# A change to a kernel

A Trainium2 kernel in raw Bass. Each change is traced through the code before it is run; then its result is given, and at the end why.

## The inputs

From the reference program:

~~~python
kernel_name = 'mk_dlrm_tower_d1_rec_r8_2b502e'
~~~

The reference program's inputs, by name, type and shape:

~~~text
r_dense_features: float32 [512, 128]
ids: int32 [512, 26]
tbl_0: float32 [12500, 128]
tbl_1: float32 [12500, 128]
tbl_2: float32 [1000, 128]
tbl_3: float32 [125000, 128]
tbl_4: float32 [1250, 128]
tbl_5: float32 [12500, 128]
tbl_6: float32 [1250, 128]
tbl_7: float32 [12500, 128]
tbl_8: float32 [1250, 128]
tbl_9: float32 [12500, 128]
tbl_10: float32 [1000, 128]
tbl_11: float32 [12500, 128]
tbl_12: float32 [1000, 128]
tbl_13: float32 [1000, 128]
tbl_14: float32 [1250, 128]
tbl_15: float32 [1000, 128]
tbl_16: float32 [1000, 128]
tbl_17: float32 [12500, 128]
tbl_18: float32 [1250, 128]
tbl_19: float32 [12500, 128]
tbl_20: float32 [1250, 128]
tbl_21: float32 [1250, 128]
tbl_22: float32 [1250, 128]
tbl_23: float32 [1250, 128]
tbl_24: float32 [1000, 128]
tbl_25: float32 [1000, 128]
W_top1: float32 [607, 512]
b_top1: float32 [512]
W_top2: float32 [512, 256]
b_top2: float32 [256]
W_top3: float32 [256, 1]
~~~

## The kernel

This version passes the check below.

~~~python
from contextlib import ExitStack
import numpy as np
import concourse.bass as bass
from concourse import mybir
F32 = mybir.dt.float32
F32R = mybir.dt.float32r
I16 = mybir.dt.int16
I32 = mybir.dt.int32
ALU = mybir.AluOpType
ACT = mybir.ActivationFunctionType
P = 128
BATCH = 512
D = 128
TABLES = 26
SLOTS = TABLES + 1
SLOT_PITCH = 32
HID1, HID2 = 512, 256
TILES = BATCH // P
RESIDENT = 11
GATHERED = TABLES - RESIDENT
FIRST_SLOT = 1 + RESIDENT
GROUPS = [(0, 4), (4, 4), (8, 4), (12, 3)]
NG = len(GROUPS)
T_BANKS = 3
PAIRS = [tuple(range(r, min(r + 2, RESIDENT))) for r in range(0, RESIDENT, 2)]
RAW_PAIRS = 3
SPLIT_PAIRS = 2
MASKS = 6
PIECE = 4
AHEAD = 3
ON_ACT = [0, 1, 1, 1, 1, 0]
QUADS = 4
MATMULS = P // QUADS
HALF = (SLOTS - 1) // 2
ROW_PITCH = 40
K_ROWS = 9
K_PAIRS = K_ROWS * HALF
K_TILES = SLOTS // K_ROWS
SPREAD = 2
WARM_UP, WARM_KEEP = 6, 10
B1, B2, W3, ROW_ID = 0, HID1 // P, HID1 // P + HID2 // P, HID1 // P + 2 * (HID2 // P)
W1D, W1P, W2, W_END = 0, 2 * HID1, (2 + K_TILES) * HID1, (2 + K_TILES) * HID1 + (HID1 // P) * HID2
def build(nc, dense_t, ids, spread_ids, pair_ids, other_ids, resident, gathered, weights, out):
    n_rows = [a.shape[1] // (len(p) * D) for a, p in zip(resident, PAIRS) for _ in p]
    kinds = sorted(set(n_rows))
    row_id = {n: ROW_ID + sum(kinds[:i]) for i, n in enumerate(kinds)}
    most = max(n_rows)
    first_step = [sum(n_rows[p[0]] for p in PAIRS[:b]) for b in range(len(PAIRS) + 1)]
    pieces = n_rows[0] // PIECE
    assert n_rows[0] == n_rows[1] == pieces * PIECE
    def made_on_dve(b, k):
        return first_step[b] + k + 1 - sum(ON_ACT[:b + 1])
    with ExitStack() as ctx:
        def sb(name, shape, dt=F32):
            return ctx.enter_context(nc.sbuf_tensor(name, shape, dt))
        def sem(name):
            return ctx.enter_context(nc.semaphore(name))
        ids_sb = sb("ids_sb", [P, ids.shape[1]], I32)
        col_sb = ids_sb[:, TILES * GATHERED:].bitcast(F32)
        emb = sb("emb", [P, 2 * GATHERED, D])
        ident = sb("ident", [P, P])
        table = sb("table", [P, RAW_PAIRS, 2 * most * D])
        high = sb("high", [P, SPLIT_PAIRS, 2 * most * D], F32R)
        low = sb("low", [P, SPLIT_PAIRS, 2 * most * D], F32R)
        ids_h = sb("ids_h", [P, RESIDENT, BATCH], I16)
        id_rows = sb("id_rows", [SPREAD, BATCH], I16)
        id_exact = sb("id_exact", [SPREAD, BATCH], F32R)
        row_of = sb("row_of", [SPREAD, SPREAD, P], F32R)
        mask = sb("mask", [P, MASKS, 2, BATCH], F32R)
        apart = sb("apart", [P, 2, BATCH], I16)
        known = sb("known", [D, 1 + RESIDENT, BATCH])
        xT = sb("xT", [D, MATMULS, QUADS, SLOT_PITCH])
        inter_s = sb("inter_s", [P, SLOTS * (ROW_PITCH + 1) + 1])
        pairs_s = sb("pairs_s", [P, K_TILES, K_PAIRS])
        pairs = sb("pairs", [P, K_TILES, P])
        w_sb = sb("w_sb", [P, W_END])
        w1_sum = sb("w1_sum", [P, HID1])
        h1 = sb("h1", [P, HID1 // P, P])
        h2 = sb("h2", [P, HID2 // P, P])
        table_load = sb("table_load", [1, 2])
        y_row = sb("y_row", [1, BATCH])
        prod = ctx.enter_context(nc.psum_tensor("prod", [P, MATMULS, SLOT_PITCH], F32))
        half_bank = [prod[:, h * MATMULS // 2:(h + 1) * MATMULS // 2, :].rearrange("p j g -> p (j g)")
                     for h in range(2)]
        bank = [ctx.enter_context(nc.psum_tensor(f"bank{i}", [P, 512], F32)) for i in range(6)]
        l1_bank = [bank[0], bank[1]]
        pt_bank = [bank[2], half_bank[0], half_bank[1]]
        l2_bank = bank[2]
        y_bank = bank[2]
        t_bank = [bank[3], bank[4], bank[5]]
        id_bank = l1_bank
        look_banks = [l1_bank, half_bank] * 3
        s_ids = sem("s_ids")
        s_warm = sem("s_warm")
        s_spread_ids = sem("s_spread_ids")
        s_pair_ids = sem("s_pair_ids")
        s_other_ids = sem("s_other_ids")
        s_id_exact = sem("s_id_exact")
        s_spread = sem("s_spread")
        s_ids_h = sem("s_ids_h")
        s_ids_h_dve = sem("s_ids_h_dve")
        s_piece = [sem(f"s_piece{i}") for i in range(2 * pieces)]
        s_table = {b: sem(f"s_table{b}") for b in range(1, len(PAIRS))}
        s_dense = sem("s_dense")
        s_w = sem("s_w")
        s_gather = [[sem(f"s_gather{i}_{g}") for g in range(NG)] for i in range(2)]
        s_first = sem("s_first")
        s_zero = sem("s_zero")
        s_ident = sem("s_ident")
        s_w1sum = sem("s_w1sum")
        s_mask = sem("s_mask")
        s_apart = sem("s_apart")
        s_mask_act = sem("s_mask_act")
        s_used = sem("s_used")
        s_high_piece = sem("s_high_piece")
        s_low_piece = sem("s_low_piece")
        s_high = sem("s_high")
        s_low = sem("s_low")
        s_known = sem("s_known")
        s_ready = sem("s_ready")
        s_kept_last = sem("s_kept_last")
        s_tr = sem("s_tr")
        s_pack = [sem(f"s_pack{g}") for g in range(NG)]
        s_prod = sem("s_prod")
        s_blk = sem("s_blk")
        s_wrap = sem("s_wrap")
        s_pick = [sem(f"s_pick{k}") for k in range(K_TILES)]
        s_ptr = sem("s_ptr")
        s_pair = [sem(f"s_pair{k}") for k in range(K_TILES)]
        s_l1 = sem("s_l1")
        s_h1_act = sem("s_h1_act")
        s_h1_dve = sem("s_h1_dve")
        s_l2 = sem("s_l2")
        s_h2 = sem("s_h2")
        s_l3 = sem("s_l3")
        s_y = sem("s_y")
        s_out = sem("s_out")
        blocks = inter_s[:, 0:SLOTS * ROW_PITCH].rearrange("s (g f) -> s g f", f=ROW_PITCH)
        def part_of(part, slots, r):
            n = n_rows[r] * D
            return part[:, r // 2 % slots, r % 2 * n:(r % 2 + 1) * n]
        def raw(r):
            return part_of(table, RAW_PAIRS, r)
        def split(part, r):
            return part_of(part, SPLIT_PAIRS, r)
        def piece(part, i):
            n = PIECE * D
            return part(i % 2)[:, i // 2 * n:(i // 2 + 1) * n]
        def raw_piece(i):
            n = PIECE * D
            first = (i % 2 * n_rows[0] + i // 2 * PIECE) * D
            return resident[0][:, first:first + n]
        warm = high[:, 1, 0:P].bitcast(F32)
        def looked(r):
            return look_banks[r // 2][r % 2][:, 0:BATCH]
        def made(step):
            return mask[:, step % MASKS, :, :]
        def partners(k):
            first = (ROW_PITCH + 1) * K_ROWS * k + 1
            rows = inter_s[:, first:first + K_ROWS * (ROW_PITCH + 1)]
            return rows.rearrange("s (g f) -> s g f", g=K_ROWS)[:, :, 0:HALF]
        def picked(k):
            return pairs_s[:, k, :].rearrange("s (g f) -> s g f", g=K_ROWS)
        def slots(first, n):
            return xT[:, :, :, first:first + n].rearrange("d j q f -> d q j f")
        def group_bank(g):
            return t_bank[g % T_BANKS]
        def pack(t, g):
            first, n = GROUPS[g]
            return (slots(FIRST_SLOT + first, n),
                    group_bank(g)[:, 0:n * P].rearrange("d (f q j) -> d q j f", f=n, q=QUADS))
        def pack_known(t, first, n):
            return (slots(first, n), known[:, first:first + n, t * P:(t + 1) * P].rearrange(
                "d f (q j) -> d q j f", q=QUADS))
        def pack_looked(r):
            return (slots(1 + r, 1), looked(r)[:, 0:P].rearrange("d (f q j) -> d q j f", f=1, q=QUADS))
        def keep_looked(r):
            return known[:, 1 + r, :], looked(r)
        def rows(t, c):
            return emb[:, t % 2 * GATHERED + c, :]
        def w1_pairs(k):
            return w_sb[0:K_PAIRS, W1P + k * HID1:W1P + (k + 1) * HID1]
        block = ctx.enter_context(nc.Block())
        @block.sync
        def _(sp):
            sp.dma_start(ids_sb[:], ids).then_inc(s_ids, 16)
            for i in range(2 * pieces):
                sp.dma_start(piece(raw, i), raw_piece(i)).then_inc(s_piece[i], 16)
            for b in range(1, len(PAIRS)):
                if b == RAW_PAIRS:
                    sp.dma_start(known[:, 0, :], dense_t).then_inc(s_dense, 16)
                    sp.wait_ge(s_low_piece, 2 * pieces)
                elif b > RAW_PAIRS:
                    sp.wait_ge(s_low, 2 * (b - RAW_PAIRS))
                sp.dma_start(table[:, b % RAW_PAIRS, 0:resident[b].shape[1]], resident[b]).then_inc(s_table[b], 16)
                if b == 1:
                    sp.dma_start(ids_h[:, 2:4, :], pair_ids.partition_broadcast(P)).then_inc(s_pair_ids, 16)
                if b == 2:
                    sp.dma_start(ids_h[:, 4:, :], other_ids.partition_broadcast(P)).then_inc(s_other_ids, 16)
                if b == RAW_PAIRS:
                    sp.dma_start(w_sb[:], weights).then_inc(s_w, 16)
            sp.wait_ge(s_y, 1 + TILES)
            sp.dma_start(out.rearrange("b o -> o b"), y_row[:]).then_inc(s_out, 16)
            sp.wait_ge(s_out, 16)
        @block.gpsimd
        def _(pool):
            nc.gpsimd.memset(ident[:], 0.0).then_inc(s_zero, 1)
            pool.wait_ge(s_zero, 1)
            nc.gpsimd.affine_select(out=ident[:], in_=ident[:], compare_op=ALU.not_equal, fill=1.0, base=0,
                                    pattern=[[-1, P]], channel_multiplier=1).then_inc(s_ident, 1)
            pool.wait_ge(s_ids, 16)
            def hold(t, i):
                if (t, i) == (1, 0):
                    pool.wait_ge(s_used, first_step[2])
                if (t, i) == (1, 8):
                    pool.wait_ge(s_used, first_step[3] + 2)
                if (t, i) == (2, 0):
                    pool.wait_ge(s_used, first_step[4] + 3)
                if (t, i) == (2, 6):
                    pool.wait_ge(s_used, first_step[5] + 3)
                if (t, i) == (2, 10):
                    pool.wait_ge(s_prod, 1)
                if (t, i) == (3, 0):
                    pool.wait_ge(s_l1, 2)
                if (t, i) == (3, 4):
                    pool.wait_ge(s_prod, 2)
                if (t, i) == (3, 9):
                    pool.wait_ge(s_l1, 4)
                if (t, i) == (3, 13):
                    pool.wait_ge(s_prod, 3)
            for t in range(TILES):
                for g, (first, n) in enumerate(GROUPS):
                    if t >= 2:
                        pool.wait_ge(s_tr, NG * (t - 2) + g + 1)
                    for c in range(first, first + n):
                        hold(t, c)
                        i = t * GATHERED + c
                        nc.gpsimd.indirect_dma_start(
                            out=rows(t, c), out_offset=None, in_=gathered[c],
                            in_offset=bass.IndirectOffsetOnAxis(ap=ids_sb[:, i:i + 1], axis=0),
                        ).then_inc(s_gather[t % 2][g], 16)
        @block.tensor
        def _(pe):
            def upper(r, k):
                nc.tensor.matmul(looked(r), split(high, r)[:, k * D:(k + 1) * D], made(k)[:, r, :],
                                 start=(k == 0), stop=False)
            def lower(r, k):
                return nc.tensor.matmul(looked(r), split(low, r)[:, k * D:(k + 1) * D], made(k)[:, r, :],
                                        start=False, stop=(k == n_rows[r] - 1))
            def look_up_first():
                for i in range(pieces):
                    first = i * PIECE
                    ahead = range(first, first + (AHEAD if i == 0 else 1))
                    for r in PAIRS[0]:
                        pe.wait_ge(s_high_piece, 2 * i + r + 1)
                        for k in ahead:
                            if r == 0:
                                pe.wait_ge(s_mask, k + 1)
                            upper(r, k)
                    for r in PAIRS[0]:
                        pe.wait_ge(s_low_piece, 2 * i + r + 1)
                        for k in ahead:
                            mm = lower(r, k)
                            if r == 1:
                                mm.then_inc(s_used, 1)
                    for k in range(first + len(ahead), first + PIECE):
                        pe.wait_ge(s_mask, k + 1)
                        for r in PAIRS[0]:
                            upper(r, k)
                        for r in PAIRS[0]:
                            mm = lower(r, k)
                        mm.then_inc(s_used, 1)
            def look_up(b):
                n = n_rows[2 * b]
                for k in range(n):
                    step = first_step[b] + k
                    if k < ON_ACT[b]:
                        pe.wait_ge(s_mask_act, sum(ON_ACT[:b]) + k + 1)
                    else:
                        pe.wait_ge(s_mask, made_on_dve(b, k))
                    for part, s_part in ((high, s_high), (low, s_low)):
                        for r in PAIRS[b]:
                            if k == 0:
                                pe.wait_ge(s_part, r - 1)
                            mm = nc.tensor.matmul(looked(r), split(part, r)[:, k * D:(k + 1) * D],
                                                  made(step)[:, r % 2, :],
                                                  start=(k == 0 and part is high),
                                                  stop=(k == n - 1 and part is low))
                    mm.then_inc(s_used, 1)
            def turn(t, g):
                first, n = GROUPS[g]
                for i in range(n):
                    mm = nc.tensor.transpose(group_bank(g)[:, i * P:(i + 1) * P], rows(t, first + i), ident[:])
                mm.then_inc(s_tr, 1)
            def turn_first(g):
                if g >= T_BANKS:
                    pe.wait_ge(s_pack[g - T_BANKS], 1)
                pe.wait_ge(s_gather[0][g], 16 * GROUPS[g][1])
                turn(0, g)
            def turn_next(p, some):
                def bank_free(g):
                    if g >= T_BANKS:
                        pe.wait_ge(s_pack[g - T_BANKS], p + 1)
                with nc.tensor.If(p == 2):
                    for g in some:
                        bank_free(g)
                        pe.wait_ge(s_gather[0][g], 32 * GROUPS[g][1])
                        turn(2, g)
                with nc.tensor.Else():
                    with nc.tensor.If(p < TILES):
                        for g in some:
                            bank_free(g)
                            pe.wait_ge(s_gather[1][g], (p + 1) * (8 * GROUPS[g][1]))
                            turn(1, g)
            def layer1(n, weights, x, last):
                return nc.tensor.matmul(l1_bank[n // 2][:, (n % 2) * P:(n % 2 + 1) * P],
                                        weights[:, n * P:(n + 1) * P], x,
                                        start=(weights is w1_sum and n % 2 == 0), stop=last,
                                        skip_group_check=True)
            def turn_pairs(p, k):
                pe.wait_ge(s_pick[k], p)
                nc.tensor.transpose(pt_bank[k][0:K_PAIRS, 0:P], pairs_s[:, k, :], ident[:]).then_inc(s_ptr, 1)
            def dense_part(samples, some):
                for n in some:
                    layer1(n, w1_sum, known[:, 0, samples], False)
            def first_pairs(some):
                for n in some:
                    layer1(n, w1_pairs(0), pairs[0:K_PAIRS, 0, :], False)
            def keep_busy(n):
                for _ in range(n):
                    nc.tensor.matmul(half_bank[1][:, 0:P], warm, warm, start=True, stop=True)
            def spread():
                for r in range(SPREAD):
                    nc.tensor.matmul(id_bank[r][:], row_of[:, r, :], id_exact[:], start=True, stop=True
                                     ).then_inc(s_spread, 1)
            def result(p):
                pe.wait_ge(s_h2, p)
                for m in range(HID2 // P):
                    mm = nc.tensor.matmul(y_bank[0:1, 0:P], col_sb[:, W3 + m:W3 + m + 1],
                                          h2[:, m, :], start=(m == 0), stop=(m == HID2 // P - 1))
                mm.then_inc(s_l3, 1)
            pe.wait_ge(s_warm, 1)
            keep_busy(WARM_UP)
            pe.wait_ge(s_id_exact, 2)
            spread()
            keep_busy(WARM_KEEP)
            look_up_first()
            pe.wait_ge(s_ident, 1)
            for b in range(1, len(PAIRS)):
                if b <= NG:
                    turn_first(b - 1)
                if b >= 2:
                    pe.wait_ge(s_known, 2 * b - 2)
                look_up(b)
            with nc.tensor.Fori(1, TILES + 1) as p:
                pe.wait_ge(s_ready, 2 * p)
                for i in range(MATMULS):
                    for q in range(QUADS):
                        x = xT[:, i, q, 0:SLOTS]
                        mm = nc.tensor.matmul(prod[SLOT_PITCH * q:SLOT_PITCH * q + SLOTS, i, 0:SLOTS], x, x,
                                              start=True, stop=True)
                mm.then_inc(s_prod, 1)
                with nc.tensor.If(p > 1):
                    result(p - 1)
                turn_next(p, (0, 1))
                samples = bass.ds((p - 1) * P, P)
                dense_part(samples, (0, 1))
                pe.wait_ge(s_y, p)
                turn_pairs(p, 0)
                dense_part(samples, (2, 3))
                pe.wait_ge(s_pair[0], p)
                first_pairs((0, 1))
                turn_pairs(p, 1)
                turn_pairs(p, 2)
                first_pairs((2, 3))
                for n in range(HID1 // P):
                    for k in range(1, K_TILES):
                        if n == 0:
                            pe.wait_ge(s_pair[k], p)
                        mm = layer1(n, w1_pairs(k), pairs[0:K_PAIRS, k, :], k == K_TILES - 1)
                    if n % 2:
                        mm.then_inc(s_l1, 1)
                turn_next(p, (2, 3))
                for half in range(2):
                    pe.wait_ge((s_h1_act, s_h1_dve)[half], p)
                    for m in range(HID2 // P):
                        for c in (2 * half, 2 * half + 1):
                            first = W2 + c * HID2 + m * P
                            mm = nc.tensor.matmul(l2_bank[:, m * P:(m + 1) * P], w_sb[:, first:first + P], h1[:, c, :],
                                                  start=(m == 0 and c == 0), stop=(c == HID1 // P - 1),
                                                  skip_group_check=True)
                mm.then_inc(s_l2, 1)
            result(TILES)
        @block.vector
        def _(dve):
            def pack_group(t, g):
                dve.wait_ge(s_tr, t * NG + g + 1)
                nc.vector.tensor_copy(*pack(t, g)).then_inc(s_ready if g == 2 else s_pack[g], 1)
            def make_mask(b, k):
                step = first_step[b] + k
                if step >= MASKS:
                    dve.wait_ge(s_used, step - MASKS + 1)
                row, n = row_id[n_rows[2 * b]] + k, len(PAIRS[b])
                nc.vector.tensor_scalar(made(step)[:, 0:n, :], ids_h[:, 2 * b:2 * b + n, :], col_sb[:, row:row + 1], None,
                                        ALU.is_equal).then_inc(s_mask, 1)
            def lower_part(r):
                b = r // 2
                if b >= SPLIT_PAIRS:
                    dve.wait_ge(s_used, first_step[b - SPLIT_PAIRS + 1])
                dve.wait_ge(s_high, r - 1)
                nc.vector.tensor_tensor(split(low, r), raw(r), split(high, r).bitcast(F32),
                                        ALU.subtract).then_inc(s_low, 1)
            def lower_pieces(i):
                for j in (2 * i, 2 * i + 1):
                    dve.wait_ge(s_high_piece, j + 1)
                    nc.vector.tensor_tensor(piece(lambda r: split(low, r), j), piece(raw, j),
                                            piece(lambda r: split(high, r), j).bitcast(F32),
                                            ALU.subtract).then_inc(s_low_piece, 1)
            nc.vector.memset(table_load[:], 0.0).then_inc(s_first, 1)
            nc.vector.memset(warm, 1.0).then_inc(s_warm, 1)
            dve.wait_ge(s_ident, 1)
            nc.vector.tensor_copy(row_of[:], ident[0:SPREAD, 0:SPREAD].unsqueeze(2).to_broadcast([SPREAD, SPREAD, P])
                                  ).then_inc(s_id_exact, 1)
            dve.wait_ge(s_spread_ids, 16)
            nc.vector.tensor_copy(id_exact[:], id_rows[:]).then_inc(s_id_exact, 1)
            dve.wait_ge(s_spread, 2)
            nc.vector.tensor_copy(ids_h[:, 1, :], id_bank[1][:]).then_inc(s_ids_h_dve, 1)
            dve.wait_ge(s_ids, 16)
            dve.wait_ge(s_ids_h, 1)
            dve.wait_ge(s_ids_h_dve, 1)
            for k in range(AHEAD):
                make_mask(0, k)
            lower_pieces(0)
            make_mask(0, AHEAD)
            lower_pieces(1)
            for k in range(AHEAD + 1, n_rows[0]):
                make_mask(0, k)
            for b in range(1, len(PAIRS)):
                if b == 1:
                    dve.wait_ge(s_pair_ids, 16)
                else:
                    dve.wait_ge(s_other_ids, 16)
                lower_part(PAIRS[b][0])
                for k in range(ON_ACT[b], n_rows[2 * b]):
                    make_mask(b, k)
                    if k == ON_ACT[b] and len(PAIRS[b]) > 1:
                        lower_part(PAIRS[b][1])
            dve.wait_ge(s_w, 16)
            nc.vector.tensor_tensor(w1_sum[:], w_sb[:, W1D:W1D + HID1], w_sb[:, W1D + HID1:W1D + 2 * HID1],
                                    ALU.add).then_inc(s_w1sum, 1)
            dve.wait_ge(s_used, first_step[-1])
            nc.vector.tensor_copy(*keep_looked(RESIDENT - 1)).then_inc(s_kept_last, 1)
            nc.vector.tensor_copy(*pack_looked(RESIDENT - 1)).then_inc(s_ready, 1)
            for t in range(TILES):
                more = t + 1 < TILES
                dve.wait_ge(s_prod, t + 1)
                if t >= 1:
                    dve.wait_ge(s_pick[1], t)
                for rows in (slice(0, K_ROWS), slice(K_ROWS, SLOTS)):
                    nc.vector.transpose(blocks[:, rows, 0:MATMULS],
                                        prod[:, :, rows].rearrange("p j g -> p g j")).then_inc(s_blk, 1)
                dve.wait_ge(s_blk, 2 * t + 2)
                nc.vector.tensor_copy(blocks[:, SLOTS - HALF:SLOTS, SLOTS:SLOTS + HALF],
                                      blocks[:, SLOTS - HALF:SLOTS, 0:HALF]).then_inc(s_wrap, 1)
                dve.wait_ge(s_wrap, t + 1)
                nc.vector.tensor_copy(picked(2), partners(2)).then_inc(s_pick[2], 1)
                if more:
                    pack_group(t + 1, 0)
                dve.wait_ge(s_ptr, t * K_TILES + 3)
                nc.vector.tensor_copy(pairs[0:K_PAIRS, 2, :], pt_bank[2][0:K_PAIRS, 0:P]).then_inc(s_pair[2], 1)
                dve.wait_ge(s_l1, t * 2 + 2)
                for n in (2, 3):
                    h = nc.vector.tensor_scalar(h1[:, n, :], l1_bank[1][:, (n - 2) * P:(n - 1) * P],
                                                col_sb[:, B1 + n:B1 + n + 1], 0.0, ALU.add, ALU.max)
                h.then_inc(s_h1_dve, 1)
                if more:
                    pack_group(t + 1, 2)
        @block.scalar
        def _(act):
            def pack_group(t, g):
                act.wait_ge(s_tr, t * NG + g + 1)
                nc.scalar.copy(*pack(t, g)).then_inc(s_ready if g == 3 and t else s_pack[g], 1)
            def keep(b):
                act.wait_ge(s_used, first_step[b + 1])
                for r in PAIRS[b]:
                    nc.scalar.copy(*keep_looked(r)).then_inc(s_known, 1)
            def upper_parts(b):
                if b >= SPLIT_PAIRS:
                    act.wait_ge(s_used, first_step[b - SPLIT_PAIRS + 1])
                else:
                    act.wait_ge(s_used, 1)
                act.wait_ge(s_table[b], 16)
                for r in PAIRS[b]:
                    nc.scalar.copy(split(high, r), raw(r)).then_inc(s_high, 1)
            def upper_pieces():
                for j in range(2 * pieces):
                    act.wait_ge(s_piece[j], 16)
                    nc.scalar.copy(piece(lambda r: split(high, r), j), piece(raw, j)).then_inc(s_high_piece, 1)
            def make_mask(b, k):
                if b == 1:
                    act.wait_ge(s_pair_ids, 16)
                else:
                    act.wait_ge(s_other_ids, 16)
                step = first_step[b] + k
                made_here = sum(ON_ACT[:b]) + k
                act.wait_ge(s_used, step - MASKS + 1)
                if made_here:
                    act.wait_ge(s_mask_act, made_here)
                row = row_id[n_rows[2 * b]] + k
                nc.scalar.activation(apart[:], ids_h[:, 2 * b:2 * b + 2, :], ACT.Abs,
                                     bias=col_sb[:, row:row + 1], scale=-1.0).then_inc(s_apart, 1)
                act.wait_ge(s_apart, made_here + 1)
                nc.scalar.activation(made(step), apart[:], ACT.Relu, bias=1.0, scale=-1.0
                                     ).then_inc(s_mask_act, 1)
            def bring_ids(r):
                act.wait_ge(s_spread, r + 1)
                nc.scalar.copy(ids_h[:, r, :], id_bank[r][:]).then_inc(s_ids_h, 1)
            act.dma_start(id_rows[:], spread_ids).then_inc(s_spread_ids, 16)
            act.wait_ge(s_first, 1)
            nc.scalar.activation(table_load[0:1, 1:2], table_load[0:1, 0:1], ACT.Relu).then_inc(s_y, 1)
            bring_ids(0)
            upper_pieces()
            upper_parts(1)
            make_mask(1, 0)
            for b in range(len(PAIRS) - 2):
                keep(b)
                upper_parts(b + 2)
                pack_group(0, b)
                if ON_ACT[b + 2]:
                    make_mask(b + 2, 0)
            act.wait_ge(s_dense, 16)
            act.wait_ge(s_known, 8)
            nc.scalar.copy(*pack_known(0, 0, 9))
            keep(4)
            act.wait_ge(s_known, 10)
            nc.scalar.copy(*pack_known(0, 9, 2)).then_inc(s_ready, 1)
            for t in range(TILES):
                more = t + 1 < TILES
                for k in (0, 1):
                    if k == 0:
                        act.wait_ge(s_blk, 2 * t + 1)
                    else:
                        act.wait_ge(s_wrap, t + 1)
                    nc.scalar.copy(picked(k), partners(k)).then_inc(s_pick[k], 1)
                for k in (0, 1):
                    act.wait_ge(s_ptr, t * K_TILES + k + 1)
                    nc.scalar.copy(pairs[0:K_PAIRS, k, :], pt_bank[k][0:K_PAIRS, 0:P]).then_inc(s_pair[k], 1)
                if more:
                    pack_group(t + 1, 1)
                    if t == 0:
                        act.wait_ge(s_kept_last, 1)
                    nc.scalar.copy(*pack_known(t + 1, 0, 1 + RESIDENT))
                act.wait_ge(s_l1, t * 2 + 1)
                for n in (0, 1):
                    h = nc.scalar.activation(h1[:, n, :], l1_bank[0][:, n * P:(n + 1) * P], ACT.Relu,
                                             bias=col_sb[:, B1 + n:B1 + n + 1])
                h.then_inc(s_h1_act, 1)
                if more:
                    pack_group(t + 1, 3)
                act.wait_ge(s_l2, t + 1)
                for m in range(HID2 // P):
                    h = nc.scalar.activation(h2[:, m, :], l2_bank[:, m * P:(m + 1) * P], ACT.Relu,
                                             bias=col_sb[:, B2 + m:B2 + m + 1])
                h.then_inc(s_h2, 1)
                act.wait_ge(s_l3, t + 1)
                nc.scalar.copy(y_row[0:1, t * P:(t + 1) * P], y_bank[0:1, 0:P]).then_inc(s_y, 1)
def kernel(**inputs):
    import concourse.bacc as bacc
    from concourse.bass_utils import run_bass_kernel_spmd
    tables = [np.asarray(inputs[f"tbl_{f}"]) for f in range(TABLES)]
    by_size = sorted(range(TABLES), key=lambda f: tables[f].shape[0])
    small = by_size[:RESIDENT]
    large = sorted(by_size[RESIDENT:])
    feature = [0] + [f + 1 for f in small + large]
    def padded(a, rows):
        return np.pad(a, ((0, rows - a.shape[0]), (0, 0)))
    per_part = {f: -(-tables[f].shape[0] // P) for f in small}
    resident = {f: padded(tables[f], P * per_part[f]) for f in small}
    row_of = {}
    for a in range(SLOTS):
        for b in range(a + 1, SLOTS):
            row_of[a, b] = D + len(row_of)
    order = []
    for g in range(SLOTS):
        for k in range(1, HALF + 1):
            a, b = feature[g], feature[(g + k) % SLOTS]
            order.append(row_of[min(a, b), max(a, b)])
    w1 = np.asarray(inputs["W_top1"])
    w2 = np.asarray(inputs["W_top2"])
    pair_rows = w1[order].reshape(K_TILES, K_PAIRS, HID1)
    ids = np.asarray(inputs["ids"], dtype=np.int32)
    per_tile = ids.reshape(TILES, P, TABLES)
    columns = [np.asarray(inputs[name]).reshape(-1, P).T for name in ("b_top1", "b_top2", "W_top3")]
    row_id = [np.arange(P * n, dtype=np.float32).reshape(P, n) for n in sorted(set(per_part.values()))]
    arrays = {
        "dense_t": np.asarray(inputs["r_dense_features"]).T,
        "ids": np.concatenate([per_tile[t][:, large] for t in range(TILES)]
                              + [c.astype(np.float32).view(np.int32) for c in map(np.ascontiguousarray, columns + row_id)],
                              axis=1),
        "spread_ids": ids[:, small[:SPREAD]].T.astype(np.int16),
        "pair_ids": ids[:, small[2:4]].T.astype(np.int16),
        "other_ids": ids[:, small[4:]].T.astype(np.int16),
        **{f"resident{b}": np.concatenate([resident[small[r]].reshape(P, -1) for r in pair], axis=1)
           for b, pair in enumerate(PAIRS)},
        **{f"tbl_{f}": tables[f] for f in large},
        "weights": np.concatenate([w1[:D], w1[w1.shape[0] - D:]] + [padded(k, P) for k in pair_rows]
                                  + list(w2.reshape(-1, P, HID2)), axis=1),
    }
    nc = bacc.Bacc("TRN2", target_bir_lowering=False, num_devices=1)
    sent, aps = {}, {}
    for name, a in arrays.items():
        a = np.ascontiguousarray(a)
        sent[f"in_{name}"] = a
        aps[name] = nc.dram_tensor(f"in_{name}", a.shape, mybir.dt.from_np(a.dtype), kind="ExternalInput").ap()
    out = nc.dram_tensor("out_y", (BATCH, 1), F32, kind="ExternalOutput").ap()
    build(nc, aps["dense_t"], aps["ids"], aps["spread_ids"], aps["pair_ids"], aps["other_ids"],
          [aps[f"resident{b}"] for b in range(len(PAIRS))], [aps[f"tbl_{f}"] for f in large],
          aps["weights"], out)
    r = run_bass_kernel_spmd(nc, [sent], core_ids=[0])
    return r.results[0]["out_y"]
~~~

## The check

Each version is built for the chip and then run in the instruction-level simulator with its race detector on. The run must end, and the outputs must be finite and agree with the reference within bounds. A version can fail by a data race, a semaphore race, a deadlock, NaN or inf, wrong values, a read of memory that it has not written, or a refusal by the build. The simulator fills memory that was never written with NaN and refuses most reads of bytes that still belong to an earlier tile. The race detector takes semaphore waits and drains, with what follows from them, as order. Queue order serves between TensorE's matmuls and transposes, except in the row-tile case below; on another engine it does not order a compute instruction's write after an earlier compute instruction's read, whatever the distance. It also counts as data races, when nothing orders them, two engines on one PSUM bank and 32-partition quadrant, reads included; two matmuls from different row tiles of one tiling mode into one bank and quadrant; and two Pool instructions in which different Q7 cores both read or both write the same 16 partitions, the cores being counted from each operand's start partition. A wait on an engine's compute instruction covers its earlier compute instructions. Most reads of SBUF or PSUM bytes last written under another tensor's name are refused, padding included.

## Change 1, to the kernel above

~~~diff
--- before.py
+++ after.py
@@ -19,6 +19,7 @@
 RESIDENT = 11
 GATHERED = TABLES - RESIDENT
 FIRST_SLOT = 1 + RESIDENT
+KNOWN_ON_DVE = 6
 GROUPS = [(0, 4), (4, 4), (8, 4), (12, 3)]
 NG = len(GROUPS)
 T_BANKS = 3
@@ -38,6 +39,7 @@
 K_TILES = SLOTS // K_ROWS
 SPREAD = 2
 WARM_UP, WARM_KEEP = 6, 10
+WARM_COLUMNS = 32
 B1, B2, W3, ROW_ID = 0, HID1 // P, HID1 // P + HID2 // P, HID1 // P + 2 * (HID2 // P)
 W1D, W1P, W2, W_END = 0, 2 * HID1, (2 + K_TILES) * HID1, (2 + K_TILES) * HID1 + (HID1 // P) * HID2
 def build(nc, dense_t, ids, spread_ids, pair_ids, other_ids, resident, gathered, weights, out):
@@ -85,11 +87,11 @@
         bank = [ctx.enter_context(nc.psum_tensor(f"bank{i}", [P, 512], F32)) for i in range(6)]
         l1_bank = [bank[0], bank[1]]
         pt_bank = [bank[2], half_bank[0], half_bank[1]]
-        l2_bank = bank[2]
+        l2_bank = [bank[2], bank[0]]
         y_bank = bank[2]
         t_bank = [bank[3], bank[4], bank[5]]
         id_bank = l1_bank
-        look_banks = [l1_bank, half_bank] * 3
+        look_banks = [l1_bank, half_bank, l1_bank, half_bank, l1_bank, [y_bank]]
         s_ids = sem("s_ids")
         s_warm = sem("s_warm")
         s_spread_ids = sem("s_spread_ids")
@@ -107,7 +109,6 @@
         s_first = sem("s_first")
         s_zero = sem("s_zero")
         s_ident = sem("s_ident")
-        s_w1sum = sem("s_w1sum")
         s_mask = sem("s_mask")
         s_apart = sem("s_apart")
         s_mask_act = sem("s_mask_act")
@@ -131,7 +132,8 @@
         s_h1_act = sem("s_h1_act")
         s_h1_dve = sem("s_h1_dve")
         s_l2 = sem("s_l2")
-        s_h2 = sem("s_h2")
+        s_h2_act = sem("s_h2_act")
+        s_h2_dve = sem("s_h2_dve")
         s_l3 = sem("s_l3")
         s_y = sem("s_y")
         s_out = sem("s_out")
@@ -328,14 +330,14 @@
                     layer1(n, w1_pairs(0), pairs[0:K_PAIRS, 0, :], False)
             def keep_busy(n):
                 for _ in range(n):
-                    nc.tensor.matmul(half_bank[1][:, 0:P], warm, warm, start=True, stop=True)
+                    nc.tensor.matmul(half_bank[1][:, 0:WARM_COLUMNS], warm, warm[:, 0:WARM_COLUMNS], start=True, stop=True)
             def spread():
                 for r in range(SPREAD):
                     nc.tensor.matmul(id_bank[r][:], row_of[:, r, :], id_exact[:], start=True, stop=True
                                      ).then_inc(s_spread, 1)
             def result(p):
-                pe.wait_ge(s_h2, p)
                 for m in range(HID2 // P):
+                    pe.wait_ge((s_h2_act, s_h2_dve)[m], p)
                     mm = nc.tensor.matmul(y_bank[0:1, 0:P], col_sb[:, W3 + m:W3 + m + 1],
                                           h2[:, m, :], start=(m == 0), stop=(m == HID2 // P - 1))
                 mm.then_inc(s_l3, 1)
@@ -365,6 +367,7 @@
                 turn_next(p, (0, 1))
                 samples = bass.ds((p - 1) * P, P)
                 dense_part(samples, (0, 1))
+                pe.wait_ge(s_kept_last, 1)
                 pe.wait_ge(s_y, p)
                 turn_pairs(p, 0)
                 dense_part(samples, (2, 3))
@@ -386,10 +389,10 @@
                     for m in range(HID2 // P):
                         for c in (2 * half, 2 * half + 1):
                             first = W2 + c * HID2 + m * P
-                            mm = nc.tensor.matmul(l2_bank[:, m * P:(m + 1) * P], w_sb[:, first:first + P], h1[:, c, :],
-                                                  start=(m == 0 and c == 0), stop=(c == HID1 // P - 1),
-                                                  skip_group_check=True)
-                mm.then_inc(s_l2, 1)
+                            mm = nc.tensor.matmul(l2_bank[m][:, 0:P], w_sb[:, first:first + P], h1[:, c, :],
+                                                  start=(c == 0), stop=(c == HID1 // P - 1))
+                        if half:
+                            mm.then_inc(s_l2, 1)
             result(TILES)
         @block.vector
         def _(dve):
@@ -447,10 +450,10 @@
                         lower_part(PAIRS[b][1])
             dve.wait_ge(s_w, 16)
             nc.vector.tensor_tensor(w1_sum[:], w_sb[:, W1D:W1D + HID1], w_sb[:, W1D + HID1:W1D + 2 * HID1],
-                                    ALU.add).then_inc(s_w1sum, 1)
+                                    ALU.add)
             dve.wait_ge(s_used, first_step[-1])
+            nc.vector.tensor_copy(*pack_looked(RESIDENT - 1)).then_inc(s_ready, 1)
             nc.vector.tensor_copy(*keep_looked(RESIDENT - 1)).then_inc(s_kept_last, 1)
-            nc.vector.tensor_copy(*pack_looked(RESIDENT - 1)).then_inc(s_ready, 1)
             for t in range(TILES):
                 more = t + 1 < TILES
                 dve.wait_ge(s_prod, t + 1)
@@ -468,6 +471,11 @@
                     pack_group(t + 1, 0)
                 dve.wait_ge(s_ptr, t * K_TILES + 3)
                 nc.vector.tensor_copy(pairs[0:K_PAIRS, 2, :], pt_bank[2][0:K_PAIRS, 0:P]).then_inc(s_pair[2], 1)
+                if more:
+                    if t == 0:
+                        dve.wait_ge(s_known, RESIDENT - 1)
+                        dve.wait_ge(s_kept_last, 1)
+                    nc.vector.tensor_copy(*pack_known(t + 1, 1 + RESIDENT - KNOWN_ON_DVE, KNOWN_ON_DVE))
                 dve.wait_ge(s_l1, t * 2 + 2)
                 for n in (2, 3):
                     h = nc.vector.tensor_scalar(h1[:, n, :], l1_bank[1][:, (n - 2) * P:(n - 1) * P],
@@ -475,6 +483,9 @@
                 h.then_inc(s_h1_dve, 1)
                 if more:
                     pack_group(t + 1, 2)
+                dve.wait_ge(s_l2, 2 * t + 2)
+                nc.vector.tensor_scalar(h2[:, 1, :], l2_bank[1][:, 0:P], col_sb[:, B2 + 1:B2 + 2], 0.0,
+                                        ALU.add, ALU.max).then_inc(s_h2_dve, 1)
         @block.scalar
         def _(act):
             def pack_group(t, g):
@@ -547,9 +558,7 @@
                     nc.scalar.copy(pairs[0:K_PAIRS, k, :], pt_bank[k][0:K_PAIRS, 0:P]).then_inc(s_pair[k], 1)
                 if more:
                     pack_group(t + 1, 1)
-                    if t == 0:
-                        act.wait_ge(s_kept_last, 1)
-                    nc.scalar.copy(*pack_known(t + 1, 0, 1 + RESIDENT))
+                    nc.scalar.copy(*pack_known(t + 1, 0, 1 + RESIDENT - KNOWN_ON_DVE))
                 act.wait_ge(s_l1, t * 2 + 1)
                 for n in (0, 1):
                     h = nc.scalar.activation(h1[:, n, :], l1_bank[0][:, n * P:(n + 1) * P], ACT.Relu,
@@ -557,11 +566,9 @@
                 h.then_inc(s_h1_act, 1)
                 if more:
                     pack_group(t + 1, 3)
-                act.wait_ge(s_l2, t + 1)
-                for m in range(HID2 // P):
-                    h = nc.scalar.activation(h2[:, m, :], l2_bank[:, m * P:(m + 1) * P], ACT.Relu,
-                                             bias=col_sb[:, B2 + m:B2 + m + 1])
-                h.then_inc(s_h2, 1)
+                act.wait_ge(s_l2, 2 * t + 1)
+                nc.scalar.activation(h2[:, 0, :], l2_bank[0][:, 0:P], ACT.Relu,
+                                     bias=col_sb[:, B2:B2 + 1]).then_inc(s_h2_act, 1)
                 act.wait_ge(s_l3, t + 1)
                 nc.scalar.copy(y_row[0:1, t * P:(t + 1) * P], y_bank[0:1, 0:P]).then_inc(s_y, 1)
 def kernel(**inputs):
~~~

### Trace

1. The diff, hunk by hunk.
- `KNOWN_ON_DVE = 6` and `WARM_COLUMNS = 32` are added.
- `l2_bank` becomes `[bank[2], bank[0]]`; the last pair of `look_banks` becomes `[y_bank]`, which is bank[2] instead of half_bank[0].
- `s_w1sum` is removed; `s_h2` splits into `s_h2_act` and `s_h2_dve`.
- `keep_busy` uses 32 columns. `result` waits per m.
- The PE loop gains `pe.wait_ge(s_kept_last, 1)`.
- Layer 2 writes one bank per m, drops `skip_group_check`, and increments `s_l2` twice per tile.
- DVE: `w1_sum` has no increment; `pack_looked` moves ahead of `keep_looked`; it gains a `pack_known` of 6 slots and the h2 column m=1.
- ACT: `pack_known` shrinks to 6 slots, its `s_kept_last` wait goes, and it makes only h2 m=0.

2. Warm-up. `half_bank[1][:, 0:32]` is [128,32], stationary `warm` [128,128], moving `warm[:, 0:32]`, written by the memset behind `s_warm`. The first real user of half_bank[1] is r=3 with `start=(k == 0 and part is high)` over all 512 columns. Nothing reads the warm output, so no loss.

3. Last resident lookup. PAIRS[5] is (10,), so `looked(10)` is `look_banks[5][0]` = bank[2], 512 columns. Did anyone use bank[2] before? `pt_bank[0]`, `l2_bank[0]` and `y_bank` appear only in the PE loop, and `id_bank` is bank[0], bank[1]. So look_up(5) meets a free bank.

4. Does leaving half_bank[0] expose unwritten bytes? The DVE transposes read all 128 partitions of `prod`, while the matmuls write 27 rows of each 32. Rows 27..31 were written by pair 3 (r=6,7) over both half banks, 128 partitions by 512 columns, through views of `prod` itself, so the name is the same. These finite leftovers land in free columns 27..31, outside `partners` except where the wrap copy overwrites them. Pair 3's reads by `keep(3)` end before look_up(5), which waits for `s_known` 8, hence before the first product.

5. Bank[2] between DVE and PE. DVE now issues `pack_looked` (`s_ready`) and then `keep_looked` (`s_kept_last`). PE at p=1 passes `s_ready` 2 while the keep may still read bank[2]. What PE does meanwhile: products into the half banks, no result (p=1), turns into bank[3], bank[4], `dense_part` (0,1) into bank[0]. Then comes `pe.wait_ge(s_kept_last, 1)`, before `turn_pairs(p, 0)` writes bank[2]. The new wait sits right before that write.

6. `w1_sum` without an increment. Its reader is `dense_part`, behind `s_ready` 2p. At p=1 the two increments are one from `pack_looked` and one from ACT's `pack_known(0, 9, 2)`; each engine gives one, and the next DVE one needs `s_prod`, so both are needed. A wait on the DVE instruction covers the earlier tensor_tensor. ACT's part also follows `s_known` 10, so bank[0], bank[1] are free of `keep(4)`. No line waits on `s_w1sum`.

7. Split of `pack_known`. ACT takes slots and known planes 0..5, DVE `pack_known(t+1, 6, 6)`: planes 6..11. Together 0..11, all 12.
- Planes 6..10 come from ACT's `keep` (r=5..9); DVE waits `s_known` 10. Plane 11 is DVE's own; it waits `s_kept_last` 1. The Trainium skill's Vector page says program order does not make a same-engine read-after-write safe, and this semaphore supplies the order.
- ACT's planes 1..5 were closed by its `s_known` 8 and 10 waits; plane 0 by `s_dense`.
- Shape: both sides [128, 4, 32, 6], partition plus three free dimensions, SBUF fp32: legal.

8. xT hazards. DVE at t=0 writes slots 6..11 for tile 1. Earlier writers were ACT (slots 6..10) and DVE (11), ordered by `s_ready`, PE, `s_prod` 1. PE's reads of tile 0 end at `s_prod` 1, which DVE awaited at the top of t. ACT reaches its write after `s_blk` 2t+1, later than that. For tile 1, PE waits `s_ready` 4: DVE's increment is in `pack_group(1, 2)`, behind the new copy; ACT's is in `pack_group(1, 3)`, behind its copy. The same holds at t=2; at t=3 `more` is False.

9. Layer 2 in two banks. At p, half 0 waits `s_h1_act` p. That increment sits on ACT's n=1 activation of bank[0], so both reads of bank[0] are over when m=1, c=0 writes bank[0] with start. Bank[2] at m=0: the transpose was read by ACT (`s_pair[0]` p awaited) and the y of p-1 was copied (`s_y` p awaited). Order: m=0 c=0,1; m=1 c=0,1; then c=2,3 for each. Each chain has its own bank, one `start` at c=0 and one stop at c=3. Could one start clear the other's bits? The PSUM page of the Trainium skill confines the clear to the bank of the output, so no. Layer 1 in bank[0] has ended with stop on n=0 and n=1 by then; the look_up chains likewise interleave two banks without `skip_group_check`.

10. `s_l2` counts. Increment only `if half`: m=0 gives 2p-1, m=1 gives 2p. ACT waits 2t+1 and reads bank[2]; DVE waits 2t+2 and reads bank[0]. At t=0: 1 and 2; t=2: 5 and 6; t=3: 7 and 8. While ACT reads bank[2], PE may still write m=1 into bank[0], a different bank. DVE's operands are PSUM [128,128], a [P,1] SBUF scalar at B2+1, and SBUF h2[:,1]; legal, and `col_sb` is loaded.

11. Is bank[0] rewritten under DVE's h2 read? Iteration p+1 on PE runs products, `result(p)`, turns, `dense_part`. `result(p)` waits `s_h2_dve` p before m=1, and `dense_part` follows it. Bank[2] is written as y at m=0 only after `s_h2_act` p, so ACT's read is over; DVE is then on bank[0]. At p=1 the If is skipped, but no h2 exists yet.

12. h2 write-after-read. At t=1 ACT and DVE rewrite h2 after `s_l2` 3 and 4, which PE issues after `result(1)`'s matmuls, and PE matmuls complete in order. Closed for both halves.

13. Deadlock. DVE at t: h1, then `pack_group(t+1, 2)`, which needs PE's `turn_next(p, (2, 3))`. That turn precedes layer 2; its g=3 needs `s_pack[0]` p+1, given earlier on DVE by `pack_group(t+1, 0)`. Then PE waits `s_h1_act` and `s_h1_dve`, both given before any `s_l2` wait. DVE then waits `s_l2`, does h2, and only afterwards waits `s_prod` t+2. PE's next product needs `s_ready` 2p+2, from DVE and ACT packs that precede their `s_l2` waits. ACT's `s_l3` needs `result`, which needs `s_h2_dve`, already free. At the end `result(4)` gives `s_l3` 4, `s_y` 5, and SP's wait for 1 + TILES = 5 is met. No cycle.

14. New or recounted semaphores: `s_h2_act` only ACT, `s_h2_dve` only DVE, `s_l2` only PE, all counting monotonically. No wait can be met by a foreign increment.

15. Weighing. Values are unchanged: layer 2 sums the same four chunks, and bias plus max equals Relu. The riskiest new access is layer 2's use of bank[0] with DVE reading it, closed by `pe.wait_ge((s_h2_act, s_h2_dve)[m], p)` on one side and the `s_h1_act` wait on the other; next is bank[2] for r=10, closed by the new `s_kept_last` wait. No fault was found; the forecast is a pass, the remaining doubt lying in checks of accumulation groups.

Verdict before the run: it passes the check (chance of passing: 90 in 100).

### Result

The version passed the check.

## Why change 1 passed

A near version failed with a data race:

~~~text
PsumBankConflict: PSUM bank conflict (core 0): Activation READ(bank2) and the earlier DVE READ(bank2) both use PSUM bank 4, partitions 0-31, and nothing orders them: the earlier instruction is DVE instruction #68 and engine Activation is only synchronized with DVE instructions through #66.
Prior Instruction I-999 : DVE TensorCopy wait:S[s_used]>=52 out=[dt.float32@known_set+5632:[[6144, 128], [1, 512]]] in=[dt.float32@bank2_set:[[512, 128], [1, 512]]]  update:S[s_kept_last]++1
Current Instruction I-1162 : ACT TensorCopy wait:S[s_used]>=52 out=[dt.float32@xT_set+11:[[4096, 128], [32, 4], [128, 32]]] in=[dt.float32@bank2_set:[[512, 128], [1, 128]]]  update:S[s_ready]++1
~~~

From that version to this one (the hunks that bear on the fault; 4 others are left out):

~~~diff
--- before.py
+++ after.py
@@ -452,6 +451,7 @@
             dve.wait_ge(s_w, 16)
             nc.vector.tensor_tensor(w1_sum[:], w_sb[:, W1D:W1D + HID1], w_sb[:, W1D + HID1:W1D + 2 * HID1],
-                                    ALU.add).then_inc(s_ready, 1)
+                                    ALU.add)
             dve.wait_ge(s_used, first_step[-1])
+            nc.vector.tensor_copy(*pack_looked(RESIDENT - 1)).then_inc(s_ready, 1)
             nc.vector.tensor_copy(*keep_looked(RESIDENT - 1)).then_inc(s_kept_last, 1)
             for t in range(TILES):
@@ -545,7 +545,5 @@
             keep(4)
             act.wait_ge(s_known, 10)
-            nc.scalar.copy(*pack_known(0, 9, 2))
-            act.wait_ge(s_used, first_step[-1])
-            nc.scalar.copy(*pack_looked(RESIDENT - 1)).then_inc(s_ready, 1)
+            nc.scalar.copy(*pack_known(0, 9, 2)).then_inc(s_ready, 1)
             for t in range(TILES):
                 more = t + 1 < TILES
~~~

The tightest place is bank[2] just after the last lookup. `looked(10)` lies there, and two copies read it once `s_used` reaches 52: `keep_looked` and `pack_looked`. In this version both stand in the vector queue, so no second engine reads `looked(10)` there.

In the near version `pack_looked` was on the scalar engine, behind its own `s_used` wait. The message pairs DVE `I-999`, writing `known_set` with `update:S[s_kept_last]++1`, with ACT `I-1162`, writing `xT_set+11`. Both wait for `s_used` 52 and read `bank2_set`, PSUM bank 4, and neither waits for the other. Moving `nc.vector.tensor_copy(*pack_looked(RESIDENT - 1)).then_inc(s_ready, 1)` to DVE removes that pair.

The rule is in the message and in the Trainium skill's PSUM page alike: two engines on one bank and quadrant need order, reads against reads included.

TensorE is held out of bank[2] by `pe.wait_ge(s_kept_last, 1)` before `turn_pairs(p, 0)`. ACT's first read there waits for `s_ptr`, which that transpose raises, so it also follows the keep.

`s_ready` 2 still needs both engines: one increment from `pack_looked`, one from `pack_known(0, 9, 2)`.

On a chip. No chip run of this version is shown, and a pass in the simulator leaves that open.

The trace in hindsight. The forecast was right. Step 5 decided it: both lookup copies are on DVE, and the `s_kept_last` wait stands before TensorE reuses bank[2]. Step 6 recounted the two `s_ready` increments. No step's conclusion is found false, but step 3 is wrong in saying that `pt_bank[0]`, `l2_bank[0]` and `y_bank` appear only in the PE loop: ACT's tile loop reads all three, later than the lookup. One gap remains: step 5 follows only TensorE and never asks whether ACT reads bank[2] while the keep runs; the wait on `s_ptr` closes that. The pass settles the doubt in step 15 about checks of accumulation groups, for this version.

To carry over. When a result moves to another PSUM bank or one of its copies moves to another engine, list every engine that reads that bank after the same producer wait. Two readers on different engines that share a bank and quadrant need order between them, such as a semaphore, even though neither writes the bank.
